# A change to a kernel

A Trainium2 kernel in raw Bass. Each change is traced through the code before it is run; then its result is given, and at the end why.

## The inputs

From the reference program:

~~~python
kernel_name = 'mk_conv_attn_hybrid_d2_conv_nhwc256_r2_bd814d'
~~~

The reference program's inputs, by name, type and shape:

~~~text
x: float32 [4, 32, 32, 128]
L0_conv_Wq: float32 [128, 128]
L0_conv_Wk: float32 [128, 128]
L0_conv_Wv: float32 [128, 128]
L0_conv_w_lr: float32 [128]
L0_conv_w_forget: float32 [128]
L0_conv_w_eta: float32 [128]
L0_conv_w1_0: float32 [128, 256]
L0_conv_w2_0: float32 [256, 128]
L0_conv_w1_1: float32 [128, 256]
L0_conv_w2_1: float32 [256, 128]
L1_attn_Wt: float32 [128, 32]
L1_attn_Wx: float32 [128, 32]
L1_attn_bh: float32 [32]
L1_attn_Wa: float32 [32, 1]
L1_attn_ba: float32 [1]
L1_ffn_Wr: float32 [128, 8]
L1_ffn_br: float32 [8]
L1_ffn_ln_g: float32 [8, 128]
L1_ffn_ln_b: float32 [8, 128]
L1_ffn_W1: float32 [8, 128, 512]
L1_ffn_b1: float32 [8, 512]
L1_ffn_W2: float32 [8, 512, 128]
L1_ffn_b2: float32 [8, 128]
~~~

## The kernel

This version passes the check below. Parts that the changes do not touch are left out, as marked.

~~~python
from contextlib import ExitStack
import concourse.bass as bass
from concourse import mybir
F32 = mybir.dt.float32
BF16 = mybir.dt.bfloat16
ALU = mybir.AluOpType
ACT = mybir.ActivationFunctionType
AX = mybir.AxisListType
B, T, C, D = 4, 32, 32, 128
S = T * C
NT = B * S // 128
DE = 256
# ... lines 13 to 15 left out
E = 8
H = 512
# ... lines 18 to 20 left out
C_ID, C_MEAN, C_GRP, C_BAND, C_EDGE, C_RANK, C_SEL = 0, 128, 256, 384, 544, 800, 808
C_ALL = C_SEL + 512
PARAMS = ("21", "11", "10", "20")
def prepare(nc, st, sb, inp, consts):
    sem = lambda name: st.enter_context(nc.semaphore(name))
# ... lines 26 to 28 left out
    with ExitStack() as ctx:
# ... lines 30 to 35 left out
        mv = ctx.enter_context(nc.sbuf_tensor("mv", [128, B, 2], F32))
# ... lines 37 to 46 left out
        load_x, load_c, load_w, load_p = sem("load_x"), sem("load_c"), sem("load_w"), sem("load_p")
# ... lines 48 to 56 left out
        with nc.Block() as block:
            @block.sync
            def _(sp):
# ... lines 60 to 63 left out
                sp.dma_start(sb["x1"][:, :, :], inp["x"].rearrange("b t c d -> (b t c) d").rearrange("(n p) d -> p n d", p=128)).then_inc(sb["load_xb"], 16)
            @block.scalar
            def _(act):
                for a, k in ((0, "L0_conv_Wq"), (128, "L0_conv_Wk"), (256, "L0_conv_Wv")):
                    act.dma_start(wcat[:, a:a + 128], inp[k]).then_inc(load_w, 16)
                for i, k in enumerate(("L0_conv_w_lr", "L0_conv_w_forget", "L0_conv_w_eta")):
                    act.dma_start(wcat[:, 384 + i:385 + i], inp[k].rearrange("(d a) -> d a", a=1)).then_inc(load_w, 16)
# ... lines 71 to 75 left out
                for g in range(T // 4):
                    act.wait_ge(xt_done, g + 1)
                    nc.scalar.copy(xf[:, 4 * g:4 * g + 4, :, :].rearrange("p t b c -> p (t b c)"), ps[g % 4][:, :]).then_inc(xf_ready, 1)
# ... lines 79 to 83 left out
                def k_turned(g):
                    act.wait_ge(qk_turned, 2 * g + 2)
                    nc.scalar.copy(sb["kf"][:, 4 * g:4 * g + 4, :].rearrange("p t n -> p (t n)"), ps[6 + g % 2][:, :]).then_inc(qk_ready, 1)
                for t in range(T):
                    act.wait_ge(proj_done, t + 1)
                    nc.scalar.copy(proj[:, t, :], ps[t % 4][:, 0:NP]).then_inc(proj_ready, 1)
# ... lines 90 to 103 left out
            def _(pe):
                cst = sb["cst"]
                ident = cst[:, C_ID:C_ID + 128]
                pe.wait_ge(load_c, 16)
                pe.wait_ge(load_x, 64)
                for t in range(T):
                    if t % 4 == 0 and t >= 16:
                        pe.wait_ge(xf_ready, t // 4 - 3)
                    i = nc.tensor.transpose(ps[(t // 4) % 4][:, 128 * (t % 4):128 * (t % 4) + 128], xs[:, t, :], ident)
# ... lines 113 to 119 left out
                pe.wait_ge(load_w, 16 * 6)
# ... lines 121 to 131 left out
                for g in range(T // 4):
# ... lines 133 to 135 left out
                    for j in range(2):
                        if g >= 2:
                            pe.wait_ge(q_copied, g - 1)
                        for i in range(4):
                            t = 4 * g + i
                            src = proj[:, t, 0:128] if j == 0 else sb["ktok"][:, t, :]
                            m = nc.tensor.transpose(ps[4 + 2 * j + g % 2][:, 128 * i:128 * i + 128], src, ident)
# ... lines 143 to 148 left out
            def _(dve):
# ... lines 150 to 157 left out
                for b in range(B):
                    i = nc.vector.bn_aggr(mv[:, b, :], bst[:, b, :, :].rearrange("p h s -> p (h s)"))
                i.then_inc(gn_chain, 1)
                dve.wait_ge(gn_chain, 2)
                nc.vector.tensor_copy(me[:, :, 0], mv[:, :, 0])
                for b in range(B):
                    i = nc.vector.scalar_tensor_tensor(out=me[:, b, 1:2], in0=mv[:, b, 0:1], scalar=mv[:, b, 0:1],
                                                       in1=mv[:, b, 1:2], op0=ALU.mult, op1=ALU.add)
# ... lines 166 to 173 left out
                nc.vector.scalar_tensor_tensor(out=gvar[:, :], in0=gvar[:, :], scalar=1e-5, in1=ge[:, :, 1],
                                               op0=ALU.add, op1=ALU.add).then_inc(gn_chain, 1)
# ... lines 176 to 181 left out
                for b in range(B):
                    nc.vector.tensor_scalar(xg[:, :, b, :], xf[:, :, b, :], grs[:, b:b + 1], gneg[:, b:b + 1],
                                            ALU.mult, ALU.add).then_inc(xg_ready, 1)
                for c in range(NCK):
                    st_ = slice(CH * c, CH * c + CH)
                    dve.wait_ge(sq_ready, c + 1)
                    nc.vector.tensor_reduce(ss[:, st_, :], squares(c).rearrange("p t (j f) -> p t j f", j=2), AX.X, ALU.add).then_inc(nrm_chain, 1)
# ... lines 189 to 197 left out
                for b in range(B):
                    nc.vector.tensor_copy(sb["coef"][:, :, b], gates[:, b, 1, :])
                    nc.vector.tensor_scalar(sb["coef"][:, :, 4 + b], gates[:, b, 0, :], -1.0, 1.0, ALU.mult, ALU.add)
# ... lines 201 to 207 left out
def learn(nc, st, sb):
    sem = lambda name: st.enter_context(nc.semaphore(name))
    with ExitStack() as ctx:
        def buf(name, shape):
            return ctx.enter_context(nc.sbuf_tensor("l_" + name, shape, F32))
# ... lines 213 to 226 left out
        def bank(name, n=1):
            return ctx.enter_context(nc.psum_tensor("lp_" + name, [128, 512 * n], F32))
# ... lines 229 to 235 left out
        wt_done, wt_ready = sem("l_wt"), sem("l_wt_ready")
# ... lines 237 to 259 left out
        def rotated(engine, forward, backward):
            forward(-1, grads=False)
            with engine.Fori(0, T - 1) as t:
# ... lines 263 to 266 left out
        with nc.Block() as block:
            @block.gpsimd
            def _(pool):
# ... lines 270 to 274 left out
                def ahead(t, k, i):
                    pool.wait_ge(em_ready, t * 3 + i)
                    pool.wait_ge(q_ready, t * 3 + i)
                    nc.gpsimd.tensor_tensor(P[k][:, :, :], P[k][:, :, :], eM[k][:, :, :], ALU.add).then_inc(p_ready, 1)
                def forward(p, grads=True, steps=True):
                    if grads:
                        ahead(p, "11", 3)
                        pool.wait_ge(q21_ready, p + 1)
                        for h in range(2):
                            pool.wait_ge(mom_ready, p * 8 + 8 + G21 + h + 1)
                            nc.gpsimd.tensor_tensor(W["21"][:, half(h), :], Q21[:, half(h), :], M["21"][:, half(h), :], ALU.add).then_inc(w_ready["21"], 1)
# ... lines 286 to 303 left out
            def _(act):
# ... lines 305 to 316 left out
                def feature(t, n, dst, width):
                    act.wait_ge(turned, t * 6 + n)
                    nc.scalar.copy(dst[:, :], ps_t[:, 0:width]).then_inc(gf_ready, 1)
                def wt(t, n, k, h):
                    act.wait_ge(wt_done, t * 6 + n + h + 1)
                    nc.scalar.copy(flat(WT[k][:, half(h), :]), wt_bank(k, h)).then_inc(wt_ready, 1)
                def masked(dst, src, ready):
                    for b in range(B):
                        i = nc.scalar.copy(dst[rows(b), b, :], src[rows(b), :])
# ... lines 326 to 332 left out
                def forward(p, grads=True, steps=True):
# ... lines 334 to 340 left out
                    nc.scalar.copy(cf[:, :], step_of(t, "coef")).then_inc(cf_in, 1)
# ... lines 342 to 352 left out
                def backward(t):
# ... lines 354 to 368 left out
                    for b in range(B):
                        i = nc.scalar.copy(km[rows(b), b, :], sb["ktok"][rows(b), bass.ds(t, 1), :].rearrange("p a n -> p (a n)"))
# ... lines 371 to 373 left out
                    nc.scalar.copy(g0c[:, :], g[0][:, :]).then_inc(g0c_ready, 1)
# ... lines 375 to 378 left out
                for k, p in (("20", ps_a), ("21", ps_t)):
                    for b in range(B):
                        i = nc.scalar.copy(W[k][:, b, :], p[:, 0:256])
# ... lines 382 to 386 left out
            def _(dve):
                def momentum(t, k, n, b):
                    dve.wait_ge(grad_done, t * 8 + n + b // 2 + 1)
                    i = nc.vector.scalar_tensor_tensor(out=M[k][:, b, :], in0=M[k][:, b, :], scalar=cf[:, b:b + 1],
                                                       in1=grad_bank(n, b // 2)[:, 256 * (b % 2):256 * (b % 2) + 256],
                                                       op0=ALU.mult, op1=ALU.add)
                    if b % 2:
                        i.then_inc(mom_ready, 1)
                def update(t, k, n, i, h):
                    dve.wait_ge(p_ready, t * 3 + i)
                    dve.wait_ge(grad_done, t * 8 + n + h + 1)
                    nc.vector.tensor_tensor(flat(W[k][:, half(h), :]), flat(P[k][:, half(h), :]), grad_bank(n, h), ALU.add).then_inc(w_ready[k], 1)
                def momentum_after(t, k, n, h):
                    nc.vector.tensor_tensor(flat(M[k][:, half(h), :]), flat(eM[k][:, half(h), :]), grad_bank(n, h), ALU.add).then_inc(mom_ready, 1)
                def slope_in(t, l):
                    dve.wait_ge(pre_ready, t * 4 + 2 * l + 2)
                    nc.vector.scalar_tensor_tensor(out=u[l][:, :], in0=aq[l][:, :], scalar=1.0, in1=ca[l][:, :],
                                                   op0=ALU.add, op1=ALU.mult).then_inc(u_ready[l], 1)
                    nc.vector.scalar_tensor_tensor(out=dd[l][:, :], in0=aq[l][:, :], scalar=1.0 / 3.0, in1=ca[l][:, :],
                                                   op0=ALU.add, op1=ALU.mult).then_inc(u_ready[l], 1)
                def slope_out(t, l):
                    dve.wait_ge(tanh_ready[l], t * 2 + 2)
                    dve.wait_ge(u_ready[l], t * 2 + 2)
                    nc.vector.scalar_tensor_tensor(out=dd[l][:, :], in0=tq[l][:, :], scalar=-1.0, in1=dd[l][:, :],
                                                   op0=ALU.add, op1=ALU.mult).then_inc(slope_ready[l], 1)
                    dve.wait_ge(slope_ready[l], t * 2 + 1)
                    nc.vector.scalar_tensor_tensor(out=gp[l][:, :], in0=th[l][:, :], scalar=0.5, in1=dd[l][:, :],
                                                   op0=ALU.mult, op1=ALU.add).then_inc(slope_ready[l], 1)
                def slope_times(t, l, p, n):
                    dve.wait_ge(slope_ready[l], t * 2 + 2)
                    dve.wait_ge(mm_done, t * 7 + n)
                    nc.vector.scalar_tensor_tensor(out=da[l][:, :], in0=gp[l][:, :], scalar=0.5, in1=p[:, 0:256],
                                                   op0=ALU.add, op1=ALU.mult).then_inc(chain, 1)
                def forward(p, grads=True, steps=True):
# ... lines 421 to 431 left out
                    if steps:
                        dve.wait_ge(mm_done, t * 7 + H1)
                        nc.vector.tensor_tensor(h1[:, :], ps_h[:, 0:128], step_of(t, "ktok"), ALU.add).then_inc(chain, 1)
                    if grads:
                        update(p, "11", G11, 3, 1)
                    if steps:
                        dve.wait_ge(chain, t * 6 + K_H1)
                        dve.wait_ge(cf_in, t + 1)
                        nc.vector.scalar_tensor_tensor(out=hv[:, :], in0=h1[:, :], scalar=cf[:, 8:9], in1=step_of(t, "vs"),
                                                       op0=ALU.mult, op1=ALU.subtract).then_inc(chain, 1)
# ... lines 442 to 449 left out
                def backward(t):
# ... lines 451 to 453 left out
                    nc.vector.scalar_tensor_tensor(out=dp[:, :], in0=ps_h[:, 0:128], scalar=cf[:, 8:9], in1=hv[:, :],
                                                   op0=ALU.mult, op1=ALU.add).then_inc(chain, 1)
# ... lines 456 to 459 left out
                    nc.vector.tensor_tensor(dh1[:, :], ps_h[:, 0:128], dp[:, :], ALU.add).then_inc(chain, 1)
# ... lines 461 to 476 left out
            def _(pe):
                ident = sb["cst"][:, C_ID:C_ID + 128]
# ... lines 479 to 490 left out
                def turn(x, width):
                    for h in range(width // 128):
                        i = nc.tensor.transpose(ps_t[:, 128 * h:128 * h + 128], x[:, 128 * h:128 * h + 128], ident)
                    i.then_inc(turned, 1)
                def turn_w(k, h):
                    for j in range(4):
                        i = nc.tensor.transpose(wt_bank(k, h)[:, 128 * j:128 * j + 128],
                                                W[k][:, 2 * h + j // 2, 128 * (j % 2):128 * (j % 2) + 128], ident)
                    i.then_inc(wt_done, 1)
# ... lines 500 to 504 left out
                def forward(p, grads=True, steps=True):
# ... lines 506 to 532 left out
                    if steps:
                        pe.wait_ge(wt_ready, t * 6 + X20 + 2)
# ... lines 535 to 549 left out
                def backward(t):
# ... lines 551 to 554 left out
                    pe.wait_ge(wt_ready, t * 6 + X21 + 2)
# ... lines 556 to 566 left out
                    pe.wait_ge(wt_ready, t * 6 + X11 + 2)
# ... lines 568 to 577 left out
                for k, p in (("20", ps_a), ("21", ps_t)):
                    for h in range(2):
                        i = nc.tensor.transpose(p[:, 128 * h:128 * h + 128], sb["first" + k][:, 128 * h:128 * h + 128], ident)
# ... lines 581 to 583 left out
def read_out(nc, st, sb, inp):
    sem = lambda name: st.enter_context(nc.semaphore(name))
    with ExitStack() as ctx:
        def buf(name, shape):
            return ctx.enter_context(nc.sbuf_tensor("r_" + name, shape, F32))
# ... lines 589 to 592 left out
        bst = buf("bst", [128, NT, 6])
        ps_a0, ps_a1 = (ctx.enter_context(nc.psum_tensor("rp_a" + n, [128, 1024], F32)) for n in "01")
        ps_h, ps_z, ps_x = (ctx.enter_context(nc.psum_tensor("rp_" + n, [128, 512], F32)) for n in "hzx")
# ... lines 596 to 601 left out
        N = B * S // 512
        order = ("10", "20", "11", "21")
        def q(n):
            return sb["qf"][:, n // 2, 16 * (n % 2):16 * (n % 2) + 16, :].rearrange("p t c -> p (t c)")
        with nc.Block() as block:
            @block.scalar
            def _(act):
                for k in range(N + 2):
                    if k < N:
                        act.wait_ge(a0_done, k + 1)
                        if k >= 2:
                            act.wait_ge(h_done, k - 1)
                        nc.scalar.activation(g0[k % 2][:, :], ps_a0[:, :], ACT.Gelu_apprx_tanh).then_inc(g0_ready, 1)
                    if k >= 2:
                        n = k - 2
                        act.wait_ge(a1_done, n + 1)
                        if n >= 2:
                            act.wait_ge(z_done, n - 1)
                        nc.scalar.activation(g1[n % 2][:, :], ps_a1[:, :], ACT.Gelu_apprx_tanh).then_inc(g1_ready, 1)
# ... lines 621 to 627 stand in the diff
                    m.then_inc(wm_turned, 1)
                for k in range(N + 4):
                    if k < N:
                        pe.wait_ge(wf_ready, 1)
                        if k >= 1:
                            pe.wait_ge(g0_ready, k)
                        for h in range(2):
# ... lines 635 to 640 stand in the diff
                        pe.wait_ge(g0_ready, n + 1)
                        if n >= 1:
                            pe.wait_ge(h_ready, n)
                        for h in range(2):
                            i = nc.tensor.matmul(ps_h[:, :], wf["20"][:, 128 * h:128 * h + 128], g0[n % 2][:, 512 * h:512 * h + 512],
                                                 start=h == 0, stop=h == 1)
                        i.then_inc(h_done, 1)
                    if 2 <= k <= N + 1:
                        n = k - 2
                        pe.wait_ge(wf_ready, 3)
                        pe.wait_ge(h_ready, n + 1)
                        if n >= 1:
                            pe.wait_ge(g1_ready, n)
                        for h in range(2):
                            i = nc.tensor.matmul(ps_a1[:, 512 * h:512 * h + 512], wf["11"][:, 128 * h:128 * h + 128], h1[n % 4][:, :],
                                                 start=True, stop=True)
                        i.then_inc(a1_done, 1)
                    if 3 <= k <= N + 2:
                        n = k - 3
# ... lines 660 to 663 left out
                        for h in range(2):
                            i = nc.tensor.matmul(ps_z[:, :], wf["21"][:, 128 * h:128 * h + 128], g1[n % 2][:, 512 * h:512 * h + 512],
                                                 start=h == 0, stop=h == 1)
                        i.then_inc(z_done, 1)
                    if 4 <= k:
# ... lines 669 to 672 left out
                        for i in range(4):
                            m = nc.tensor.transpose(ps_x[:, 128 * i:128 * i + 128], z[n % 2][:, 128 * i:128 * i + 128], ident)
                        m.then_inc(x_done, 1)
            @block.vector
            def _(dve):
                for i, k in enumerate(order):
                    w = wm.get(k, wf[k])
                    nc.vector.tensor_reduce(w[:, :], sb["w" + k][:, :, :].rearrange("p b n -> p n b"), AX.X, ALU.add).then_inc(wf_sum, 1)
                    dve.wait_ge(wf_sum, i + 1)
                    nc.vector.tensor_scalar(w[:, :], w[:, :], 1.0 / B, None, ALU.mult).then_inc(wf_ready, 1)
                    if k in wm:
                        dve.wait_ge(wm_turned, 1 if k == "20" else 2)
                        nc.vector.tensor_copy(wf[k][:, :], ps_z[:, 0:256] if k == "20" else ps_x[:, 0:256]).then_inc(wt_copied, 1)
                for k in range(1, N + 5):
                    if k <= N:
# ... lines 688 to 692 left out
                        nc.vector.tensor_tensor(h1[n % 4][:, :], ps_h[:, :], q(n), ALU.add).then_inc(h_ready, 1)
                    if 3 <= k <= N + 2:
# ... lines 695 to 699 left out
                        nc.vector.tensor_tensor(z[n % 2][:, :], ps_z[:, :], h1[n % 4][:, :], ALU.add).then_inc(z_ready, 1)
                    if 4 <= k <= N + 3:
# ... lines 702 to 704 left out
                        x1 = sb["x1"][:, 4 * n:4 * n + 4, :].rearrange("p t f -> p (t f)")
                        nc.vector.tensor_tensor(x1, ps_x[:, :], x1, ALU.add).then_inc(x1_ready, 1)
                    if 5 <= k:
                        n = k - 5
                        dve.wait_ge(x1_ready, n + 1)
                        for i in range(4):
                            m = nc.vector.bn_stats(bst[:, 4 * n + i, :], sb["x1"][:, 4 * n + i, :])
                        m.then_inc(st_ready, 1)
                        dve.wait_ge(st_ready, n + 1)
                        for i in range(4):
                            m = nc.vector.bn_aggr(sb["mv"][:, 4 * n + i, :], bst[:, 4 * n + i, :])
                        m.then_inc(mv_ready, 1)
def attend(nc, st, sb, inp):
    sem = lambda name: st.enter_context(nc.semaphore(name))
    HALF = WIN // 2
    QL, QN = WIN - 1, (WIN - 1) + S + WIN
    R = 8
    GR = WIN // 4
    SPAN = S + WIN
    NTB = S // 128
    with ExitStack() as ctx:
        def buf(name, shape):
            return ctx.enter_context(nc.sbuf_tensor("t_" + name, shape, F32))
        xl = buf("xl", [128, NT, 128])
        xlf = buf("xlf", [128, NT * 128])
# ... lines 730 to 733 left out
        hs = [buf(f"h{i}", [128, SPAN]) for i in range(R)]
# ... lines 735 to 741 left out
        std, rstd = buf("std", [128, NT]), buf("rstd", [128, NT])
        bst = buf("bst", [128, NT, 6])
# ... lines 744 to 765 left out
        def add(ns, eng, i):
# ... lines 767 to 769 left out
            nc_out = hs[i % R][:, :].rearrange("p (g i) -> p g i", i=WIN)
# ... lines 771 to 773 left out
            ns.tensor_tensor(nc_out, qv, kv, ALU.add).then_inc(sum_ready[on_pool(i)], 1)
        with nc.Block() as block:
# ... lines 776 to 791 left out
            def _(pool):
# ... lines 793 to 804 left out
                for i in range(WIN):
                    if on_pool(i):
                        add(nc.gpsimd, pool, i)
            @block.scalar
            def _(act):
                act.wait_ge(ve, 1)
                nc.scalar.activation(std[:, :], std[:, :], ACT.Sqrt).then_inc(std_ready, 1)
                for g in range(NT // 4):
                    act.wait_ge(xl_turned, g + 1)
                    nc.scalar.copy(xlf[:, 512 * g:512 * g + 512], ps[g % 2][:, :]).then_inc(xlf_ready, 1)
                act.wait_ge(cleared, 4)
                act.wait_ge(load, 16 * 7)
                for h in range(2):
# ... lines 818 to 820 left out
                    nc.scalar.copy(kp[:, HALF + 512 * h:HALF + 512 * h + 512], ps[4 + h][:, :]).then_inc(qk_ready, 1)
                for i in range(WIN):
                    act.wait_ge(sum_ready[on_pool(i)], nth(i))
                    t0 = -starts(order[i])[1]
                    nc.scalar.activation(hs[i % R][:, t0:t0 + S], hs[i % R][:, t0:t0 + S], ACT.Tanh).then_inc(tanh_ready, 1)
                act.wait_ge(e_done, GR)
                for h in range(2):
                    nc.scalar.copy(es[:, 512 * h:512 * h + 512], ps_e[:, 512 * h:512 * h + 512]).then_inc(es_ready, 1)
                act.wait_ge(soft, 3)
                nc.scalar.activation(e[:, :, :, :], e[:, :, :, :], ACT.Exp).then_inc(exp_ready, 1)
                for n in range(NTB):
# ... lines 832 to 834 left out
                    nc.scalar.copy(at1[n % 2][:, :], ps[n % 2][:, :])
                    nc.scalar.copy(at2[n % 2][:, :], ps[2 + n % 2][0:32, :]).then_inc(at_ready, 1)
            @block.tensor
            def _(pe):
                ident = sb["cst"][:, C_ID:C_ID + 128]
                for g in range(NT // 4):
# ... lines 841 to 843 left out
                    for i in range(4):
                        m = nc.tensor.transpose(ps[g % 2][:, 128 * i:128 * i + 128], xl[:, 4 * g + i, :], ident)
                    m.then_inc(xl_turned, 1)
                pe.wait_ge(load, 16 * 7)
                pe.wait_ge(xlf_ready, NT // 4)
# ... lines 849 to 855 left out
                for r in range(GR):
                    pe.wait_ge(tanh_ready, 4 * r + 4)
                    for h in range(2):
                        for g in range(4):
                            i = 4 * r + g
                            t0 = -starts(order[i])[1] + 512 * h
                            m = nc.tensor.matmul(ps_e[32 * g:32 * g + 32, 512 * h:512 * h + 512], wag[:, r, :],
                                                 hs[i % R][:, t0:t0 + 512], start=r == 0, stop=r == GR - 1)
                    m.then_inc(e_done, 1)
                pe.wait_ge(es_ready, 2)
                for n in range(NTB):
                    m = nc.tensor.transpose(ps_e[:, 128 * n:128 * n + 128], es[:, 128 * n:128 * n + 128], ident)
# ... lines 868 to 870 left out
                for k in range(NTB + 1):
                    if k < NTB:
# ... lines 873 to 876 left out
                        for b in range(B):
                            nc.tensor.transpose(ps[n % 2][:, 128 * b:128 * b + 128], am[n % 2][:, b, 0:128], ident)
                        for b in range(B):
                            m = nc.tensor.transpose(ps[2 + n % 2][0:32, 128 * b:128 * b + 128], am[n % 2][:, b, 128:160], ident)
# ... lines 881 to 893 left out
            def _(dve):
                mv = sb["mv"]
                nc.vector.tensor_scalar(std[:, :], mv[:, :, 1], 1e-5, None, ALU.add).then_inc(ve, 1)
# ... lines 897 to 899 left out
                for n in range(NT):
                    nc.vector.tensor_scalar(xl[:, n, :], sb["x1"][:, n, :], mv[:, n, 0:1], rstd[:, n:n + 1],
                                            ALU.subtract, ALU.mult).then_inc(xl_ready, 1)
                dve.wait_ge(qk_ready, 2)
                for i in range(WIN):
                    if not on_pool(i):
                        add(nc.vector, dve, i)
# ... lines 907 to 909 left out
                for b in range(B):
                    m = nc.vector.scalar_tensor_tensor(out=e[:, :, b, :], in0=pe_[:, :, b, :], scalar=ba[:, 0:1], in1=edge,
                                                       op0=ALU.add, op1=ALU.add)
# ... lines 913 to 918 left out
                nc.vector.tensor_tensor(er, er, bc, ALU.subtract).then_inc(soft, 1)
                dve.wait_ge(exp_ready, 1)
                nc.vector.tensor_reduce(mx[:, :], er, AX.X, ALU.add).then_inc(soft, 1)
# ... lines 922 to 927 left out
                x1v = sb["x1"][:, :, :].rearrange("p (b n) f -> p b n f", b=B)
                for k in range(NTB + 3):
# ... lines 930 to 936 left out
                    if 2 <= k < NTB + 2:
                        n = k - 2
                        dve.wait_ge(v_done, n + 1)
                        nc.vector.tensor_tensor(x1v[:, :, n, :], ps[4 + n % 2][:, :].rearrange("p (b f) -> p b f", b=B),
                                                x1v[:, :, n, :], ALU.add).then_inc(x2_ready, 1)
                    if k >= 3:
                        n = k - 3
                        dve.wait_ge(x2_ready, n + 1)
                        for b in range(B):
                            m = nc.vector.bn_stats(bst[:, NTB * b + n, :], sb["x1"][:, NTB * b + n, :])
                        m.then_inc(st_ready, 1)
                        dve.wait_ge(st_ready, n + 1)
                        for b in range(B):
                            m = nc.vector.bn_aggr(mv[:, NTB * b + n, :], bst[:, NTB * b + n, :])
                        m.then_inc(mv_ready, 1)
                dve.wait_ge(mv_ready, NTB)
def experts(nc, st, sb, inp, out):
    sem = lambda name: st.enter_context(nc.semaphore(name))
    NH = H // 128
    with ExitStack() as ctx:
        def buf(name, shape, dt=F32):
            return ctx.enter_context(nc.sbuf_tensor("f_" + name, shape, dt))
# ... lines 959 to 965 stand in the diff
        m1, mk = buf("m1", [128, NT]), buf("mk", [128, NT])
# ... lines 967 to 972 stand in the diff
        w1g = [buf(f"w1g{i}", [128, H]) for i in range(2)]
        w1s, w2s = [split(f"w1s{i}", [128, H]) for i in range(2)], [split(f"w2s{i}", [128, NH, 128]) for i in range(2)]
        xs = split("xs", [128, NT * 128])
        hs = [split(f"hs{i}", [128, NH, 512]) for i in range(2)]
        w2 = [buf(f"w2{i}", [128, NH, 128]) for i in range(2)]
        hb = [buf(f"hb{i}", [128, NH]) for i in range(2)]
        hh = [buf(f"hh{i}", [128, NH, 512]) for i in range(2)]
        PRODUCTS = ((0, 0), (0, 1), (1, 0))
        ps_h = [ctx.enter_context(nc.psum_tensor(f"fp_h{i}", [128, 512], F32)) for i in range(4)]
        ps_y = [ctx.enter_context(nc.psum_tensor(f"fp_y{i}", [128, 512], F32)) for i in range(2)]
        ps_r, ps_b = (ctx.enter_context(nc.psum_tensor("fp_" + n, [128, 512], F32)) for n in "rb")
        x_hi, x_lo, w_hi, w_lo, h_hi, h_lo = (sem("f_" + n) for n in ("xhi", "xlo", "whi", "wlo", "hhi", "hlo"))
        load, load_w, stored = sem("f_load"), [sem("f_lw0"), sem("f_lw1")], sem("f_out")
        nrm, sq1 = sem("f_nrm"), sem("f_sq")
        xn_ready, xn_turned, xnf_ready = sem("f_xn"), sem("f_turn"), sem("f_xnf")
        lg_done, rt, ex_ready = sem("f_lg"), sem("f_rt"), sem("f_ex")
# ... lines 989 to 998 stand in the diff
                sp.dma_start(wr[:, :], inp["L1_ffn_Wr"]).then_inc(load, 16)
                sp.dma_start(br[:, :], inp["L1_ffn_br"].partition_broadcast(128)).then_inc(load, 16)
                sp.dma_start(b2[:, :], inp["L1_ffn_b2"]).then_inc(load, 16)
                sp.dma_start(rowp[0:E, :], inp["L1_ffn_ln_g"]).then_inc(load, 16)
                sp.dma_start(rowp[E:2 * E, :], inp["L1_ffn_ln_b"]).then_inc(load, 16)
                sp.dma_start(rowp[2 * E:NROW, :], inp["L1_ffn_b1"].rearrange("e (h p) -> (e h) p", p=128)).then_inc(load, 16)
                for e in range(E):
                    if e >= 2:
                        sp.wait_ge(w_lo, 2 * (e - 1))
                        sp.wait_ge(hb_done, e - 1)
                    sp.dma_start(w1[e % 2][:, :], inp["L1_ffn_W1"][e]).then_inc(load_w[e % 2], 16)
                    sp.dma_start(w2[e % 2][:, :, :], inp["L1_ffn_W2"][e].rearrange("(h p) d -> p h d", p=128)).then_inc(load_w[e % 2], 16)
                ov = out.rearrange("b t c d -> (b t c) d").rearrange("(n p) d -> p n d", p=128)
                for n in range(NCH):
                    sp.wait_ge(y_used, 4 * (NN - NCH + n + 1))
                    sp.dma_start(ov[:, 4 * n:4 * n + 4, :], sb["x1"][:, 4 * n:4 * n + 4, :]).then_inc(stored, 16)
                sp.wait_ge(stored, 16 * NCH)
            @block.scalar
            def _(act):
                act.wait_ge(nrm, 1)
                nc.scalar.activation(std[:, :], std[:, :], ACT.Sqrt).then_inc(sq1, 1)
                act.wait_ge(nrm, 5)
                nc.scalar.activation(s2[:, :], v2[:, :], ACT.Sqrt).then_inc(sq1, 1)
                for g in range(NT // 4):
                    act.wait_ge(xn_turned, g + 1)
# ... lines 1024 to 1036 stand in the diff
                    if n >= 2:
                        act.wait_ge(y_done, n - 1)
                    for a in range(2):
# ... lines 1040 to 1048 stand in the diff
                    pool.wait_ge(w_ready, e + 1)
                    pool.wait_ge(load_w[e % 2], 32 * (e // 2 + 1))
                    if e >= 2:
                        pool.wait_ge(y_done, NCH * (e - 1))
                    for i, (w, ws) in enumerate(((w1g, w1s), (w2, w2s))):
                        w, (hi, lo) = w[e % 2], ws[e % 2]
                        w, hi, lo = (x[(slice(None),) * (2 + i)] for x in (w, hi, lo))
# ... lines 1056 to 1061 stand in the diff
                pe.wait_ge(load, 96)
                nc.tensor.transpose(ps_b[:, 0:NROW], rowp[:, :], ident[0:NROW, 0:NROW]).then_inc(col_done, 1)
                for g in range(NT // 4 + 1):
                    if g < NT // 4:
                        if g >= 2:
# ... lines 1067 to 1108 stand in the diff
                            if n >= 1:
                                pe.wait_ge(h_ready, NH * (n - 1) + h + 1)
                            for i, (a, c) in enumerate(PRODUCTS):
# ... lines 1112 to 1125 stand in the diff
                            for h in range(NH):
                                for j, (a, c) in enumerate(PRODUCTS):
# ... lines 1128 to 1133 stand in the diff
                def prepare_w(e):
                    if e >= 2:
                        dve.wait_ge(w_lo, 2 * (e - 1))
                    dve.wait_ge(load_w[e % 2], 32 * (e // 2 + 1))
# ... lines 1138 to 1144 stand in the diff
                dve.wait_ge(nrm, 2)
                nc.vector.tensor_tensor(v2[:, :], r1[:, :], r1[:, :], ALU.mult).then_inc(nrm, 1)
                dve.wait_ge(nrm, 3)
                nc.vector.tensor_tensor(v2[:, :], v2[:, :], mv[:, :, 1], ALU.mult).then_inc(nrm, 1)
                dve.wait_ge(nrm, 4)
                nc.vector.tensor_scalar(v2[:, :], v2[:, :], 1e-5, None, ALU.add).then_inc(nrm, 1)
                dve.wait_ge(sq1, 2)
                nc.vector.reciprocal(r12[:, :], s2[:, :]).then_inc(nrm, 1)
                dve.wait_ge(nrm, 6)
# ... lines 1154 to 1166 stand in the diff
                dve.wait_ge(col_ready, 1)
                prepare_w(0)
                for g in range(NT // 4):
# ... lines 1170 to 1175 stand in the diff
                    i.then_inc(rt, 1)
                    dve.wait_ge(rt, step[0])
                def per_tile(v):
                    return v.rearrange("p (n a) -> p n a", a=1).to_broadcast([128, NT, E])
                def per_expert(v):
                    return v.rearrange("p (a e) -> p a e", a=1).to_broadcast([128, NT, E])
# ... lines 1182 to 1188 stand in the diff
                link(nc.vector.tensor_tensor(key[:, :, :], key[:, :, :], rank, ALU.mult))
                link(nc.vector.tensor_reduce(mk[:, :], key[:, :, :], AX.X, ALU.max))
                link(nc.vector.tensor_tensor(sel[:, :, :], key[:, :, :], per_tile(mk[:, :]), ALU.is_ge))
                link(nc.vector.scalar_tensor_tensor(out=lg2[:, :, :], in0=sel[:, :, :], scalar=-3.0e38, in1=lg[:, :, :],
                                                    op0=ALU.mult, op1=ALU.add))
                link(nc.vector.tensor_reduce(mk[:, :], lg2[:, :, :], AX.X, ALU.max))
                link(nc.vector.tensor_tensor(key[:, :, :], lg2[:, :, :], per_tile(mk[:, :]), ALU.is_ge))
                link(nc.vector.tensor_tensor(key[:, :, :], key[:, :, :], rank, ALU.mult))
                link(nc.vector.tensor_tensor(ex[:, :, :], lg[:, :, :], per_tile(m1[:, :]), ALU.subtract))
                link(nc.vector.tensor_reduce(mk[:, :], key[:, :, :], AX.X, ALU.max))
                link(nc.vector.tensor_tensor(key[:, :, :], key[:, :, :], per_tile(mk[:, :]), ALU.is_ge))
                link(nc.vector.tensor_tensor(sel[:, :, :], sel[:, :, :], key[:, :, :], ALU.add))
                dve.wait_ge(ex_ready, 1)
                nc.vector.tensor_tensor(ex[:, :, :], ex[:, :, :], sel[:, :, :], ALU.mult).then_inc(shares, 1)
                dve.wait_ge(shares, 1)
                nc.vector.tensor_reduce(m1[:, :], ex[:, :, :], AX.X, ALU.add).then_inc(shares, 1)
                dve.wait_ge(shares, 2)
                nc.vector.reciprocal(m1[:, :], m1[:, :]).then_inc(shares, 1)
# ... lines 1207 to 1215 stand in the diff
                            dve.wait_ge(h_hi, 2 * k + a + 1)
                            nc.vector.tensor_tensor(hs[k % 2][1][:, 2 * a:2 * a + 2, :], hh[k % 2][:, 2 * a:2 * a + 2, :],
                                                    hs[k % 2][0][:, 2 * a:2 * a + 2, :], ALU.subtract).then_inc(h_lo, 1)
                    if k == 0:
                        continue
                    n = k - 1
# ... lines 1222 to 1232 stand in the diff
                    for i in range(4):
                        j = 4 * (n % NCH) + i
                        nc.vector.scalar_tensor_tensor(out=sb["x1"][:, j, :], in0=ps_y[n % 2][:, 128 * i:128 * i + 128],
                                                       scalar=sel[:, j, e:e + 1], in1=sb["x1"][:, j, :],
                                                       op0=ALU.mult, op1=ALU.add).then_inc(y_used, 1)
def build(nc, inp, consts, out, stop=None, dbg=None):
    with ExitStack() as st:
        sb = {}
        def alloc(name, shape, dt=F32, stack=st):
            sb[name] = stack.enter_context(nc.sbuf_tensor("s_" + name, shape, dt))
        alloc("cst", [128, C_ALL])
        alloc("x1", [128, NT, 128])
        alloc("mv", [128, NT, 2])
        sb["load_xb"] = st.enter_context(nc.semaphore("load_xb"))
        mem = st.enter_context(ExitStack())
        alloc("qf", [128, B, T, C], stack=mem)
        for k in ("10", "20", "11", "21"):
            alloc("w" + k, [128, B, 256], stack=mem)
            alloc("first" + k, [128, 256], stack=mem)
# ... lines 1252 to 1279 left out
def shape_constants():
# ... lines 1281 to 1292 left out
    c[:, C_RANK:C_RANK + E] = E - np.arange(E)
# ... lines 1294 to 1314 left out
~~~

## The check

Each version is built for the chip and then run in the instruction-level simulator with its race detector on. The run must end, and the outputs must be finite and agree with the reference within bounds. A version can fail by a data race, a semaphore race, a deadlock, NaN or inf, wrong values, a read of memory that it has not written, or a refusal by the build. The simulator fills memory that was never written with NaN and refuses most reads of bytes that still belong to an earlier tile. The race detector takes semaphore waits and drains, with what follows from them, as order. Queue order serves between TensorE's matmuls and transposes, except in the row-tile case below; on another engine it does not order a compute instruction's write after an earlier compute instruction's read, whatever the distance. It also counts as data races, when nothing orders them, two engines on one PSUM bank and 32-partition quadrant, reads included; two matmuls from different row tiles of one tiling mode into one bank and quadrant; and two Pool instructions in which different Q7 cores both read or both write the same 16 partitions, the cores being counted from each operand's start partition. A wait on an engine's compute instruction covers its earlier compute instructions. Most reads of SBUF or PSUM bytes last written under another tensor's name are refused, padding included.

## Change 1, to the kernel above

~~~diff
--- before.py
+++ after.py
@@ -621,7 +621,7 @@
             @block.tensor
             def _(pe):
                 ident = sb["cst"][:, C_ID:C_ID + 128]
-                for i, k, p in ((2, "20", ps_z), (4, "21", ps_x)):
+                def turn_mean(i, k, p):
                     pe.wait_ge(wf_ready, i)
                     for h in range(2):
                         m = nc.tensor.transpose(p[:, 128 * h:128 * h + 128], wm[k][:, 128 * h:128 * h + 128], ident)
@@ -635,6 +635,10 @@
                             i = nc.tensor.matmul(ps_a0[:, 512 * h:512 * h + 512], wf["10"][:, 128 * h:128 * h + 128], q(k),
                                                  start=True, stop=True)
                         i.then_inc(a0_done, 1)
+                    if k == 0:
+                        turn_mean(2, "20", ps_z)
+                    if k == 1:
+                        turn_mean(4, "21", ps_x)
                     if 1 <= k <= N:
                         n = k - 1
                         pe.wait_ge(wt_copied, 1)
@@ -959,7 +963,7 @@
         def split(name, shape):
             return [buf(name + part, shape, BF16) for part in ("_hi", "_lo")]
         std, r1, v2, s2, r12 = (buf(n, [128, NT]) for n in ("std", "r1", "v2", "s2", "r12"))
-        xn = buf("xn", [128, 4, 128])
+        xn = buf("xn", [128, 8, 128])
         xnf = buf("xnf", [128, NT * 128])
         wr, br = buf("wr", [128, E]), buf("br", [128, E])
         lg, key, sel, ex, lg2 = (buf(n, [128, NT, E]) for n in ("lg", "key", "sel", "ex", "lg2"))
@@ -967,6 +971,7 @@
         wt8 = buf("wt8", [E, NT * 128])
         b2 = buf("b2", [E, 128])
         NROW = 2 * E + E * NH
+        HB = NT * E
         rowp, colp = buf("rowp", [NROW, 128]), buf("colp", [128, NROW])
         lng, lnb, b1t = colp[:, 0:E], colp[:, E:2 * E], colp[:, 2 * E:NROW].rearrange("p (e h) -> p e h", h=NH)
         w1 = [buf(f"w1{i}", [128, H]) for i in range(2)]
@@ -989,10 +994,15 @@
         wt_done, wt_ready, bt_done, bt_used = sem("f_wt"), sem("f_wtr"), sem("f_bt"), sem("f_btu")
         w_ready, hb_done, hb_ready = sem("f_w"), sem("f_hbd"), sem("f_hb")
         h_done, h_ready, y_done, y_used = sem("f_h"), sem("f_hr"), sem("f_y"), sem("f_yu")
-        col_done, col_ready, lg_copied = sem("f_cold"), sem("f_col"), sem("f_lgc")
-        xn_used, shares = sem("f_xnu"), sem("f_shares")
+        col_done, col_ready = sem("f_cold"), sem("f_col")
+        shares, h_lo_first = sem("f_shares"), sem("f_hlo0")
         NCH = S * B // 512
         NN = E * NCH
+        def split_done(engine, n):
+            if n == 0:
+                engine.wait_ge(h_lo_first, 2)
+            else:
+                engine.wait_ge(h_lo, 2 * n)
         with nc.Block() as block:
             @block.sync
             def _(sp):
@@ -1024,13 +1034,11 @@
                     nc.scalar.copy(xnf[:, 512 * g:512 * g + 512], ps_y[g % 2][:, :]).then_inc(xnf_ready, 1)
                     act.wait_ge(xnf_ready, g + 1)
                     nc.scalar.copy(xs[0][:, 512 * g:512 * g + 512], xnf[:, 512 * g:512 * g + 512]).then_inc(x_hi, 1)
-                act.wait_ge(rt, 12)
-                nc.scalar.activation(ex[:, :, :], ex[:, :, :], ACT.Exp).then_inc(ex_ready, 1)
                 for n in range(NN):
                     e = n // NCH
                     act.wait_ge(hb_ready, e + 1)
                     if n >= 2:
-                        act.wait_ge(h_lo, 2 * (n - 1))
+                        split_done(act, n - 2)
                     for h in range(NH):
                         act.wait_ge(h_done, NH * n + h + 1)
                         nc.scalar.activation(hh[n % 2][:, h, :], ps_h[h][:, :], ACT.Gelu, bias=hb[e % 2][:, h:h + 1]).then_inc(h_ready, 1)
@@ -1040,9 +1048,12 @@
                         act.wait_ge(h_ready, NH * n + 2 * a + 2)
                         nc.scalar.copy(hs[n % 2][0][:, 2 * a:2 * a + 2, :], hh[n % 2][:, 2 * a:2 * a + 2, :]).then_inc(h_hi, 1)
                     if n == 0:
-                        for g in range(NT // 4):
-                            act.wait_ge(wt_done, g + 1)
-                            nc.scalar.copy(wt8[:, 512 * g:512 * g + 512], ps_y[g % 2][0:E, :]).then_inc(wt_ready, 1)
+                        act.wait_ge(rt, 12)
+                        nc.scalar.activation(ex[:, :, :], ex[:, :, :], ACT.Exp).then_inc(ex_ready, 1)
+                    if 1 < n <= NT // 4 + 1:
+                        g = n - 2
+                        act.wait_ge(wt_done, g + 1)
+                        nc.scalar.copy(wt8[:, 512 * g:512 * g + 512], ps_r[0:E, :]).then_inc(wt_ready, 1)
             @block.gpsimd
             def _(pool):
                 for e in range(E):
@@ -1056,6 +1067,11 @@
                         nc.gpsimd.tensor_copy(hi, w).then_inc(w_hi, 1)
                         pool.wait_ge(w_hi, 2 * e + i + 1)
                         nc.gpsimd.tensor_tensor(lo, w, hi, ALU.subtract).then_inc(w_lo, 1)
+                    if e == 0:
+                        for a in range(2):
+                            pool.wait_ge(h_hi, a + 1)
+                            nc.gpsimd.tensor_tensor(hs[0][1][:, 2 * a:2 * a + 2, :], hh[0][:, 2 * a:2 * a + 2, :],
+                                                    hs[0][0][:, 2 * a:2 * a + 2, :], ALU.subtract).then_inc(h_lo_first, 1)
             @block.tensor
             def _(pe):
                 ident = sb["cst"][:, C_ID:C_ID + 128]
@@ -1067,42 +1083,43 @@
                             pe.wait_ge(xnf_ready, g - 1)
                         for i in range(4):
                             pe.wait_ge(xn_ready, 4 * g + i + 1)
-                            m = nc.tensor.transpose(ps_y[g % 2][:, 128 * i:128 * i + 128], xn[:, i, :], ident)
-                            m.then_inc(xn_used, 1) if i < 3 else m.then_inc(xn_turned, 1)
+                            m = nc.tensor.transpose(ps_y[g % 2][:, 128 * i:128 * i + 128], xn[:, 4 * (g % 2) + i, :], ident)
+                        m.then_inc(xn_turned, 1)
                     if g >= 1:
                         pe.wait_ge(xnf_ready, g)
                         for n in range(4 * g - 4, 4 * g):
                             m = nc.tensor.matmul(ps_r[:, E * n:E * n + E], xnf[:, 128 * n:128 * n + 128], wr[:, :], start=True, stop=True)
                 m.then_inc(lg_done, 1)
-                def turn_weights():
+                def hidden_bias(e):
+                    pe.wait_ge(load_w[e % 2], 32 * (e // 2 + 1))
+                    pe.wait_ge(col_ready, 1)
+                    for h in range(NH):
+                        m = nc.tensor.matmul(ps_r[:, HB + h:HB + h + 1], w1[e % 2][:, 128 * h:128 * h + 128], lnb[:, e:e + 1], start=True, stop=True)
+                    m.then_inc(hb_done, 1)
+                def turn_weights(g):
                     pe.wait_ge(rt, 16)
-                    for g in range(NT // 4):
-                        if g >= 2:
-                            pe.wait_ge(wt_ready, g - 1)
-                        for i in range(4):
-                            m = nc.tensor.transpose(ps_y[g % 2][0:E, 128 * i:128 * i + 128], sel[:, 4 * g + i, :], ident)
-                        m.then_inc(wt_done, 1)
+                    if g >= 1:
+                        pe.wait_ge(wt_ready, g)
+                    for i in range(4):
+                        m = nc.tensor.transpose(ps_r[0:E, 128 * i:128 * i + 128], sel[:, 4 * g + i, :], ident)
+                    m.then_inc(wt_done, 1)
                 def output_bias(g):
-                    pe.wait_ge(wt_ready, NT // 4)
+                    pe.wait_ge(wt_ready, g + 1)
                     if g >= 1:
                         pe.wait_ge(bt_used, g)
                     for i in range(4):
                         n = 4 * g + i
                         m = nc.tensor.matmul(ps_b[:, 128 * i:128 * i + 128], wt8[:, 128 * n:128 * n + 128], b2[:, :], start=True, stop=True)
                     m.then_inc(bt_done, 1)
-                pe.wait_ge(lg_copied, 1)
+                hidden_bias(0)
                 for k in range(NN + 1):
                     if k < NN:
                         n, e = k, k // NCH
-                        if n % NCH == 0:
-                            pe.wait_ge(load_w[e % 2], 32 * (e // 2 + 1))
-                            pe.wait_ge(col_ready, 1)
-                            if e >= 1:
-                                pe.wait_ge(hb_ready, e)
-                            for h in range(NH):
-                                m = nc.tensor.matmul(ps_r[:, h:h + 1], w1[e % 2][:, 128 * h:128 * h + 128], lnb[:, e:e + 1], start=True, stop=True)
-                            m.then_inc(hb_done, 1)
-                            pe.wait_ge(w_lo, 2 * e + 1)
+                        if n % NCH == 0 and e >= 1:
+                            pe.wait_ge(hb_ready, e)
+                            pe.wait_ge(wt_ready, min(NT // 4, NCH * e - 1))
+                            hidden_bias(e)
+                        pe.wait_ge(w_lo, 2 * e + 1)
                         if e == 0:
                             pe.wait_ge(x_lo, n + 1)
                         for h in range(NH):
@@ -1112,14 +1129,10 @@
                                 m = nc.tensor.matmul(ps_h[h][:, :], w1s[e % 2][a][:, 128 * h:128 * h + 128],
                                                      xs[c][:, 512 * (n % NCH):512 * (n % NCH) + 512], start=i == 0, stop=i == 2)
                             m.then_inc(h_done, 1)
-                    if k == 0:
-                        turn_weights()
-                    if 1 <= k <= NT // 4:
-                        output_bias(k - 1)
                     if k >= 1:
                         n, e = k - 1, (k - 1) // NCH
                         pe.wait_ge(w_lo, 2 * e + 2)
-                        pe.wait_ge(h_lo, 2 * (n + 1))
+                        split_done(pe, n)
                         if n >= 2:
                             pe.wait_ge(y_used, 4 * (n - 1))
                         for i in range(4):
@@ -1128,6 +1141,11 @@
                                     m = nc.tensor.matmul(ps_y[n % 2][:, 128 * i:128 * i + 128], hs[n % 2][a][:, h, 128 * i:128 * i + 128],
                                                          w2s[e % 2][c][:, h, :], start=(h, j) == (0, 0), stop=(h, j) == (NH - 1, 2))
                         m.then_inc(y_done, 1)
+                    if 2 <= k < NT // 4 + 2:
+                        output_bias(k - 2)
+                    if 1 <= k <= NT // 4:
+                        pe.wait_ge(hb_ready, k // NCH + 1)
+                        turn_weights(k - 1)
             @block.vector
             def _(dve):
                 mv = sb["mv"]
@@ -1138,7 +1156,7 @@
                     nc.vector.tensor_scalar(w1g[e % 2][:, :], w1[e % 2][:, :], lng[:, e:e + 1], None, ALU.mult).then_inc(w_ready, 1)
                 def prepare_b(e):
                     dve.wait_ge(hb_done, e + 1)
-                    nc.vector.tensor_tensor(hb[e % 2][:, :], ps_r[:, 0:NH], b1t[:, e, :], ALU.add).then_inc(hb_ready, 1)
+                    nc.vector.tensor_tensor(hb[e % 2][:, :], ps_r[:, HB:HB + NH], b1t[:, e, :], ALU.add).then_inc(hb_ready, 1)
                 nc.vector.tensor_scalar(std[:, :], mv[:, :, 1], 1e-5, None, ALU.add).then_inc(nrm, 1)
                 dve.wait_ge(sq1, 1)
                 nc.vector.reciprocal(r1[:, :], std[:, :]).then_inc(nrm, 1)
@@ -1154,13 +1172,9 @@
                 nc.vector.tensor_tensor(r12[:, :], r12[:, :], r1[:, :], ALU.mult).then_inc(nrm, 1)
                 dve.wait_ge(nrm, 7)
                 for n in range(NT):
-                    if n >= 4:
-                        g, i = (n - 4) // 4, (n - 4) % 4
-                        if i < 3:
-                            dve.wait_ge(xn_used, 3 * g + i + 1)
-                        else:
-                            dve.wait_ge(xn_turned, g + 1)
-                    nc.vector.tensor_scalar(xn[:, n % 4, :], sb["x1"][:, n, :], mv[:, n, 0:1], r12[:, n:n + 1],
+                    if n >= 8 and n % 4 == 0:
+                        dve.wait_ge(xn_turned, (n - 8) // 4 + 1)
+                    nc.vector.tensor_scalar(xn[:, n % 8, :], sb["x1"][:, n, :], mv[:, n, 0:1], r12[:, n:n + 1],
                                             ALU.subtract, ALU.mult).then_inc(xn_ready, 1)
                 dve.wait_ge(col_done, 1)
                 nc.vector.tensor_copy(colp[:, :], ps_b[:, 0:NROW]).then_inc(col_ready, 1)
@@ -1170,6 +1184,7 @@
                     dve.wait_ge(x_hi, g + 1)
                     nc.vector.tensor_tensor(xs[1][:, 512 * g:512 * g + 512], xnf[:, 512 * g:512 * g + 512],
                                             xs[0][:, 512 * g:512 * g + 512], ALU.subtract).then_inc(x_lo, 1)
+                prepare_b(0)
                 step = [0]
                 def link(i):
                     step[0] += 1
@@ -1182,7 +1197,6 @@
                 rank = per_expert(sb["cst"][:, C_RANK:C_RANK + E])
                 dve.wait_ge(lg_done, 1)
                 link(nc.vector.tensor_tensor(lg[:, :, :], ps_r[:, 0:NT * E].rearrange("p (n e) -> p n e", e=E), per_tile(s2[:, :]), ALU.mult))
-                dve.sem_inc(lg_copied, 1)
                 link(nc.vector.tensor_tensor(lg[:, :, :], lg[:, :, :], per_expert(br[:, :]), ALU.add))
                 link(nc.vector.tensor_reduce(m1[:, :], lg[:, :, :], AX.X, ALU.max))
                 link(nc.vector.tensor_tensor(key[:, :, :], lg[:, :, :], per_tile(m1[:, :]), ALU.is_ge))
@@ -1207,9 +1221,9 @@
                 dve.wait_ge(shares, 3)
                 nc.vector.tensor_tensor(sel[:, :, :], ex[:, :, :], per_tile(m1[:, :]), ALU.mult).then_inc(rt, 1)
                 for k in range(NN + 1):
-                    if k % NCH == 0 and k < NN:
+                    if k % NCH == 0 and 0 < k < NN:
                         prepare_b(k // NCH)
-                    if k < NN:
+                    if 0 < k < NN:
                         if k >= 2:
                             dve.wait_ge(y_done, k - 1)
                         for a in range(2):
@@ -1222,11 +1236,14 @@
                     e = n // NCH
                     if n % NCH == 1 and e + 1 < E:
                         prepare_w(e + 1)
-                    if n < NT // 4:
-                        dve.wait_ge(bt_done, n + 1)
-                        x = sb["x1"][:, 4 * n:4 * n + 4, :].rearrange("p n f -> p (n f)")
+                    if 2 <= n < NT // 4 + 2:
+                        g = n - 2
+                        dve.wait_ge(bt_done, g + 1)
+                        dve.wait_ge(y_used, 4 * g + 4)
+                        x = sb["x1"][:, 4 * g:4 * g + 4, :].rearrange("p n f -> p (n f)")
                         nc.vector.tensor_tensor(x, ps_b[:, :], x, ALU.add).then_inc(bt_used, 1)
-                        dve.wait_ge(bt_used, n + 1)
+                    if NCH <= n < 2 * NCH:
+                        dve.wait_ge(bt_used, n - NCH + 1)
                     dve.wait_ge(y_done, n + 1)
                     if n >= NCH:
                         dve.wait_ge(y_used, 4 * (n - NCH + 1))
~~~

### Trace

1. The hunks, in order.
 - read_out PE: the `for i, k, p` loop becomes `turn_mean`, called at k = 0 (ps_z) and k = 1 (ps_x).
 - `xn` grows from 4 to 8 slots.
 - `HB = NT * E` = 256 is added as a column offset into ps_r.
 - Semaphores `lg_copied` and `xn_used` go, `h_lo_first` comes, with the helper `split_done`.
 - ACT: Exp moves into n = 0; the wt8 copies are spread over n = 2..9 and read ps_r.
 - Pool: at e = 0 it forms the low half of hs[0].
 - PE: the transposes use eight xn slots; `hidden_bias(e)` is new; `turn_weights(g)` and `output_bias(g)` are spread over k.
 - DVE: prepare_b reads ps_r[256:260]; prepare_b(0) moves early; the xn waits change; the k = 0 split is dropped; the bias add lags by two.
 - Constants: S = 1024, NT = 32, NCH = 8, NN = 64, NT//4 = 8, NH = 4.

2. read_out. PE k = 0 waits wf_ready 1, writes ps_a0, then `turn_mean(2, "20", ps_z)` waits wf_ready 2. DVE makes the "10" and "20" means with no wait on PE, then waits wm_turned 1 and copies ps_z. At k = 1 PE waits g0_ready 1, which ACT gives from a0_done 1, and then wf_ready 4. DVE reaches 4 after its first copy, which needs only wm_turned 1. The h matmul at k = 1 waits wt_copied 1. Each transpose goes to a bank that no other matmul uses before k = 3. The waits ahead of ps_z at k = 3 and ps_x at k = 4 are in left-out lines that the diff does not alter. No cycle here.

3. The xn ring. DVE at n = 8 waits xn_turned (0)//4+1 = 1, then fills slots 0..3, which PE group 0 read. At n = 12 it waits 2 and fills 4..7; at n = 28 it waits 6, and group 5 used 4..7. PE at group g reads `4 * (g % 2) + i` after xn_ready 4g+i+1. The removed xn_used has no waiter left. The growth is 2 KiB, and the experts buffers add to far less than the partition holds. The ring is sound.

4. ps_r at the start. Logits fill columns 0..255, then `hidden_bias(0)` writes 256..259 of the same bank. Does a start=True there damage logits? The Trainium skill on PSUM says that clearing the bits leaves the data, and nothing accumulates later. DVE reads 256..259 after hb_done 1, which follows every logit matmul on PE; the logits read comes next on DVE. The first later PE write is turn_weights(0) at k = 1, behind hb_ready 1 and rt 16. rt 16 is issued after the logits read, so it covers it. The bank is ordered.

5. Softmax chain. DVE issues prepare_b(0) before the links, so hb_ready 1 lets ACT do n = 0. The links count lg 1, +br 2, m1 3, key 4, then 5..11, ex = 12, and the remaining three reach 15; the final multiply gives 16. ACT at n = 0 finishes its Gelu and high halves, waits rt 12, runs Exp, and DVE goes on from ex_ready 1. ACT's n = 0 needs h_done 4, hence x_lo 1 and w_lo 1, and DVE's part in both comes before it blocks on ex_ready. No cycle.

6. Low half of n = 0. Pool waits h_hi 1 and 2, reads hh[0] and hs[0][0], writes hs[0][1], and increments h_lo_first twice. PE at k = 1 uses `split_done(pe, 0)`, so it waits for 2. ACT at n = 2 overwrites hh[0] after split_done(act, 0). DVE at k = 2 overwrites hs[0][1] after y_done 1. For n ≥ 1, h_lo reaches 2n after DVE k = n, as `split_done` asks. All operands are in SBUF, legal for Pool.

7. The spread turn_weights, output_bias and wt8 copies, first and middle trips. PE k = 1 ends with turn_weights(0): wt_done 1. PE k = 2 issues the h products, the y of n = 1, then output_bias(0), which waits wt_ready 1. ACT copies g = n − 2 at the end of trip n, so g = 0 comes at n = 2, whose h_done values PE has already supplied. Then turn_weights(1) waits wt_ready 1. At k = 5, output_bias(3) waits wt_ready 4, which ACT gives at n = 5. At k = 7, output_bias(5) and turn_weights(6) wait wt_ready 6, which ACT gives at n = 7 with g = 5. These trips pass, and PE leaves k = 7 with wt_done 7.

8. The trip k = 8 on PE. Now `n % NCH == 0 and e >= 1` with e = 1. PE waits hb_ready 1, which holds, then `pe.wait_ge(wt_ready, min(NT // 4, NCH * e - 1))` = min(8, 7) = 7. Has ACT given seven? Its copies by trip: n = 2 gives 1, n = 3 gives 2, n = 4 gives 3, n = 5 gives 4, n = 6 gives 5, n = 7 gives 6. The seventh, g = 6, belongs to n = 8.

9. What stands before that copy in ACT's trip n = 8? The first line of the trip is `act.wait_ge(hb_ready, e + 1)` with e = 8//8 = 1, so hb_ready 2. The copy is at the end of the trip, and the Gelu waits on h_done 33 and up lie between. hb_ready is incremented only in prepare_b: once early, then by DVE at k = 8 with prepare_b(1), which waits `hb_done, e + 1` = 2. hb_done 2 comes only from `hidden_bias(1)` on PE, which stands behind the wt_ready 7 wait. So PE waits for ACT, ACT for DVE, and DVE for PE. No other line increments any of these three semaphores. The cycle depends on no timing.

10. Could the h products have let ACT on? h_done for n = 8 is issued after hidden_bias(1) as well, so even without the hb_ready wait ACT would lack it. The cycle holds twice over.

11. Remaining places. The lagged bias add: DVE at n = 2 waits bt_done 1 from PE k = 2, then y_used 4, and adds to chunk 0; for n = 8..15 it waits bt_used n−7 before touching that chunk again. PE writes ps_b again only after bt_used g, and the first time after col_ready, so the bank is ordered. turn_weights(g) writes ps_r after wt_ready g, so ACT has read it. No race is seen in trips 0 to 7.

12. Weighing. Every earlier place closes, and outputs are stored only after much later trips, so no value is compared before the stop. The first fault met is certain on every schedule: at k = 8 PE waits for wt_ready 7 while it stands at 6, with ACT on hb_ready 2 and DVE on hb_done 2. The forecast is a deadlock.

Verdict before the run: it deadlocks (chance of passing: 3 in 100).

### Result

The version failed with a data race.

~~~text
RaceCondition: Single-core race (core 0)
READ(f_sel) without proper synchronization with prior op WRITE(f_sel) which is DVE instruction #1504, but this READ is only synchronized with DVE instructions through #1503.
Prior Instruction I-8514 : DVE TensorTensor wait:S[f_shares]>=3 out=[dt.float32@f_sel_set:[[256, 128], [1, 256]]] in=[dt.float32@f_ex_set:[[256, 128], [1, 256]], dt.float32@f_m1_set:[[32, 128], [1, 32], [0, 8]]] op=AluOpType.mult  update:S[f_rt]++1
Current Instruction I-8520 : DVE TensorScalarPtr wait:S[f_y]>=1 out=[dt.float32@s_x1_set:[[4096, 128], [1, 128]]] in=[dt.float32@fp_y0_set:[[512, 128], [1, 128]], dt.float32@f_sel_set:[[256, 128], [1, 1]], dt.float32@s_x1_set:[[4096, 128], [1, 128]]] op0=AluOpType.mult reverse0=False op1=AluOpType.add reverse1=False apply_transpose=False is_tensor_scalar_addr=False is_scalar_tensor_tensor=True is_tensor_tensor_scan=False negate_second_output=False  update:S[f_yu]++1
~~~

## Trying a fix

The message names the last multiply of the shares, which writes `sel` and raises `rt` to 16, and the first `scalar_tensor_tensor` into `x1`, waiting on `f_y` 1. Before the change, PE ran `turn_weights()` with its wait for `rt` 16 at k = 0, ahead of `y_done` 1, so that wait covered `sel`. Now `turn_weights(0)` follows `y_done` 1 on PE, and DVE only knows `shares` 3, one instruction short. DVE needs its own wait for 16 right after the multiply, which covers every later read. Independently, steps 8 and 9 find a certain stop at k = 8. The wait for 7 there guards columns 256 to 259, so it stays; ACT must copy group n - 1 in trip n instead.

~~~diff
--- before.py
+++ after.py
@@ -1051,6 +1051,6 @@
                         act.wait_ge(rt, 12)
                         nc.scalar.activation(ex[:, :, :], ex[:, :, :], ACT.Exp).then_inc(ex_ready, 1)
-                    if 1 < n <= NT // 4 + 1:
-                        g = n - 2
+                    if 1 <= n <= NT // 4:
+                        g = n - 1
                         act.wait_ge(wt_done, g + 1)
                         nc.scalar.copy(wt8[:, 512 * g:512 * g + 512], ps_r[0:E, :]).then_inc(wt_ready, 1)
@@ -1221,4 +1221,5 @@
                 dve.wait_ge(shares, 3)
                 nc.vector.tensor_tensor(sel[:, :, :], ex[:, :, :], per_tile(m1[:, :]), ALU.mult).then_inc(rt, 1)
+                dve.wait_ge(rt, 16)
                 for k in range(NN + 1):
                     if k % NCH == 0 and 0 < k < NN:
~~~

Fifteen links and the multiply make `rt` 16, so the new wait ends and orders `sel`. ACT's trip n now waits `wt_done` n, which PE gives at the end of k = n; everything PE needs there comes from ACT's high halves of trip n or from earlier trips, save `hb_ready` 2 at k = 8, which DVE's `prepare_b(1)` gives after PE's own `hidden_bias(1)`. After trip 7 `wt_ready` is 7, so k = 8 passes, and trip 8 makes it 8. The risk is a further race in the later trips, which the first stop hid. Chance of passing: 88 in 100.

The patched version passed the check.

The run confirms that the patched version passes, race and stop both gone; it was not run on a chip. The patch cures the race with a completion wait on `rt` 16. The `g = n - 1` copy removes the stop that steps 8 and 9 found, though no run tested either hunk alone. It gives up the one-trip lag of the `wt8` copies, since ACT's trip n now ends behind PE's `turn_weights` of k = n, and DVE's freedom to start trip 1 before the multiply ends.

## Why change 1 failed

The deciding rule comes from the message and the check: DVE queue order alone orders no read after a write. In the earlier kernel DVE also waited for bt_done 1 at n = 0, and `output_bias` followed wt_ready, wt_done and `pe.wait_ge(rt, 16)`, which ordered the read.

On a chip, the Trainium skill's VectorE page says a per-partition scalar written by the preceding op is read stale, but one intervening DVE op removed this when measured. Here two low-half subtractions at k = 1 stand between, so the stale read is unlikely on a chip (not run); the measurement is no guarantee.

The trace in hindsight. Step 5 counted "the final multiply gives 16" without asking who waits for 16 before DVE reads `sel`. Step 11 then said "No race is seen in trips 0 to 7" without visiting the `scalar=sel[:, j, e:e + 1]` read at n = 0. Printed code showed it: the bias block is now `if 2 <= n < NT // 4 + 2`, which takes bt_done away from n = 0, and `split_done(pe, n)` and y_done precede `turn_weights(k - 1)` on PE.

Step 12 was false in saying "Every earlier place closes" and in calling the deadlock the first fault; the race comes at k = 1. The deadlock of steps 8 and 9 recounts correctly from the code, though no run reached it. The patched version lacks it: `g = n - 1` makes n = 7 give the seventh copy.

To carry over. When a block holding a cross-engine wait is delayed by some trips, list every operand that the wait ordered by transitivity, an engine's own earlier writes included, and find the wait that covers each in the trips now left without it.
